# A change to a kernel

A Trainium2 kernel in raw Bass. Each change is traced through the code before it is run; then its result is given, and at the end why.

## The kernel

This version passes the check below. Parts that the changes do not touch are left out, as marked.

~~~python
# ... lines 1 to 7 stand in the diff
P = 128
NT = 16
BN = P * NT
GT = 8
ET = 8
HT = 4
D = 64
# ... lines 15 to 20 left out
class Sizes:
    def __init__(self, nodes, edges):
        self.nodes, self.edges = nodes, edges
        self.nb = -(-nodes // BN) + 1
        self.nb += self.nb % 2
        self.tiles = self.nb * NT
        self.etiles = self.nb * ET
        assert self.etiles * P >= edges
        self.ix_columns = -(-self.etiles // IX) * IX
        self.rows = self.nb * BN
        assert nodes < self.rows - BN
        self.pad_node = (self.nb - 1) * BN
        self.wide = -(-(self.tiles + NT) // P) * P
def build(nc, z, a, out):
    ctx = ExitStack()
    NB = z.nb
    def sb(name, shape, dt=F32):
        return ctx.enter_context(nc.sbuf_tensor(name, shape, dt))
    def dram(name, shape, dt=F32):
        return nc.dram_tensor(name, shape, dt).ap()
# ... lines 41 to 44 left out
    def kept(name):
        return f"{name}_{current[0]}" if name[0:2] == "g_" else name
    def S(name):
        if name in POOL_DMAS:
            key = kept(name)
            if key not in soft:
                soft[key] = ctx.enter_context(nc.semaphore(key))
            return soft[key]
        if name not in names:
            names[name] = sets[current[0]][len(names)]
        return names[name]
    def since(name):
        return base.get(kept(name), 0) if name in POOL_DMAS else first[0]
    def carry(name, count):
        base[kept(name)] = since(name) + count
# ... lines 60 to 67 left out
    def now(uses):
        return uses + (1 + first[0])
    def before(uses):
        return uses + first[0]
    def landed(name, uses, dmas=1):
        return uses * (16 * dmas) + (16 * dmas + since(name))
    s1_t, n1_t = dram("s1_t", [z.rows, H]), dram("n1_t", [z.rows, H])
    s2_t, n2_t = dram("s2_t", [z.rows, D]), dram("n2_t", [z.rows, D])
    x1_t, y1_t, y2_t = (dram(n, [z.rows, D]) for n in ("x1_t", "y1_t", "y2_t"))
# ... lines 77 to 82 stand in the diff
    def block_of(table, m, width):
        return table[bass.ds(m * BN, BN), :].rearrange("(p j) f -> p (j f)", p=P)
    src_ix = sb("src_ix", [P, z.ix_columns], I32)
    dst_ix = sb("dst_ix", [P, z.ix_columns], I32)
    dst_f = sb("dst_f", [P, z.etiles])
    window = sb("window", [P, 2, z.wide])
    slots = sb("slots", [1, 2, z.tiles], I32)
    flag = sb("flag", [1, 4], I32)
    deg = sb("deg", [P, z.tiles])
    invdeg = sb("invdeg", [P, z.tiles])
    dis = sb("dis", [P, z.tiles])
    ident = sb("ident", [P, P])
    iota = sb("iota", [P, P])
    eps_c = sb("eps_c", [P, 1])
    w0 = sb("w0", [P, H])
    w1 = sb("w1", [P, 2 * H])
    w2 = sb("w2", [P, H])
    wg1, wg2, wi1, wi2 = (sb(n, [P, P]) for n in ("wg1", "wg2", "wi1", "wi2"))
    wm1 = sb("wm1", [P, H])
    wm1e = sb("wm1e", [P, H])
    wm2 = sb("wm2", [P, P])
    wu1, wu2 = sb("wu1", [P, H]), sb("wu2", [P, P])
    b0c, bg1c, bi1c, bm1c, bu1c = (sb(n, [P, 1]) for n in ("b0c", "bg1c", "bi1c", "bm1c", "bu1c"))
    b1r, b2r, bg2r, bi2r, bm2r, bu2r = (
        sb(n, [P, w]) for n, w in (("b1r", H), ("b2r", D), ("bg2r", D), ("bi2r", D), ("bm2r", D), ("bu2r", D)))
    ps_all = ctx.enter_context(nc.psum_tensor("ps_all", [P, 8 * 512], F32))
    ps = [ps_all[:, 512 * i:512 * (i + 1)] for i in range(8)]
    def work(name, bytes_):
        return sb(name, [P, bytes_ // 4])
    HOT = 2 * 2 * GT * P
    RING_D, RING_H = RING * (D + 1), RING * H
    arena = sb("arena", [P, RING_D + 2 * HOT])
    ring = arena[:, 0:RING_H]
    load_a = [work(f"load_a{u}", NT * H * 4) for u in range(2)]
    load_b = [work(f"load_b{u}", NT * D * 4) for u in range(2)]
    store_a = [work(f"store_a{u}", NT * H * 4) for u in range(2)]
    store_b = [work(f"store_b{u}", NT * H * 4) for u in range(2)]
    tmp = [[work(f"tmp{k}{q}", 2048) for q in range(2)] for k in range(2)]
# ... lines 121 to 126 stand in the diff
    def setup():
        pro = ExitStack()
        def tb(name, shape, dt=F32):
            return pro.enter_context(nc.sbuf_tensor(name, shape, dt))
        E = z.etiles
        ring_i = ring[:, :].bitcast(I32)
        used = [0]
        def part(n, dt=I32):
# ... lines 135 to 137 left out
            return v if dt == I32 else v.bitcast(dt)
# ... lines 139 to 148 left out
        sc_i = tb("sc_i", [32, 6, 32], I32)
        viol = tb("viol", [P, 4])
        kw = tb("kw", [P, z.wide // P], I32)
        kw2 = tb("kw2", [P, z.wide // P], I32)
        tid = tb("tid", [P, z.wide // P])
        win_g = tb("win_g", [P, 2, 2, P], I32)
        win_f = tb("win_f", [P, 2, 2, P])
        iota_i = tb("iota_i", [P, P], I32)
        tid_i = tb("tid_i", [P, z.wide // P], I32)
        zero_i = tb("zero_i", [1, 2 * NT], I32)
        steps = E // CH
        NW = z.wide // P
        with nc.Block() as block:
            n_loads = [0]
            @block.sync
            def _(sp):
# ... lines 165 to 199 left out
                NR = z.tiles - NT
                sp.dma_start(win_d[NT:z.tiles], pref_d[0, 0:NR]).then_inc(S("tabs2"), 16)
                sp.dma_start(win_d[0:NT].rearrange("(o n) -> o n", o=1), zero_i[:, 0:NT]).then_inc(S("tabs2"), 16)
                for k in range(2):
                    sp.dma_start(slot_d[k, NT:z.tiles], pref_d[1 + k, 0:NR]).then_inc(S("tabs2"), 16)
                    sp.dma_start(slot_d[k:k + 1, 0:NT], zero_i[:, 0:NT]).then_inc(S("tabs2"), 16)
                left = z.wide - z.tiles
                for at in range(0, left, NT):
                    n = min(NT, left - at)
                    sp.dma_start(win_d[z.tiles + at:z.tiles + at + n].rearrange("(o n) -> o n", o=1), zero_i[:, 0:n]).then_inc(S("tabs2"), 16)
                sp.wait_ge(S("tabs2"), 16 * (6 + len(range(0, left, NT))))
# ... lines 211 to 217 left out
            def _(pool):
# ... lines 219 to 232 left out
                for c in range(NW):
                    if c >= 2:
                        pool.wait_ge(S("winf"), c - 1)
                    for k, ix in enumerate((kw, kw2)):
                        pool.indirect_dma_start(
                            out=win_g[:, c % 2, k, :], out_offset=None, in_=a["dst_rows"],
                            in_offset=bass.IndirectOffsetOnAxis(ap=ix[:, c:c + 1], axis=0)).then_inc(S(f"wing{c % 2}"), 16)
            @block.vector
            def _(ve):
# ... lines 242 to 262 left out
                step(V.tensor_scalar(tid[:, :], tid[:, :], float(-P), float(P * NT), ALU.mult, ALU.add))
# ... lines 264 to 308 left out
                step(V.tensor_scalar(sc[:, CC, :], sc[:, 11, :], float(z.tiles - NT), None, ALU.is_lt))
# ... lines 310 to 355 left out
    g_mask = sb("g_mask", [P, P])
    g_dst = sb("g_dst", [P, P], I32)
    g_small = sb("g_small", [P, 4])
    g_ix = sb("g_ix", [P, 3], I32)
    BIG = 1 << 22
    class General:
        def __init__(self, sums, width, table=None, direct=None):
            self.sums, self.width, self.table, self.direct = sums, width, table, direct
        def sync(self, sp):
            W = self.width
            sp.wait_ge(S("g_zero"), now(0))
            with sp.Fori(0, z.nb) as m:
                sp.dma_start(block_of(self.sums, m, W), store_a[0][:, 0:NT * W]).then_inc(S("g_cleared"), 16)
            def tile(m, t):
                k = m * ET + t
                sp.wait_ge(S("g_same"), before(k))
                sp.dma_start(g_dst[:, :], a["dst_rows"][bass.ds(k, 1), :].rearrange("o e -> (o e)").partition_broadcast(P)).then_inc(S("g_dst"), 16)
                if self.direct is not None:
                    sp.wait_ge(S("g_sum"), before(k))
                    block = self.direct[bass.ds(m * ET * P, ET * P), :].rearrange("(p t) f -> p t f", t=ET)
                    sp.dma_start(g_rows[:, 0:W], block[:, t, :]).then_inc(S("g_direct"), 16)
            with sp.Fori(0, NB) as m:
                for t in range(ET):
                    tile(m, t)
        def gpsimd(self, pool):
# ... lines 381 to 385 left out
            pool.wait_ge(S("g_cleared"), before(16 * z.nb))
            with pool.Fori(0, z.etiles) as k:
                pool.wait_ge(S("g_ix"), now(k))
                gate(pool)
                if self.table is not None:
                    pool.wait_ge(S("g_sum"), before(k))
                    gate(pool)
                    pool.indirect_dma_start(out=g_rows[:, 0:W], out_offset=None, in_=self.table,
                                            in_offset=bass.IndirectOffsetOnAxis(ap=g_ix[:, 0:1], axis=0)).then_inc(S("g_rows"), 16)
                pool.indirect_dma_start(out=g_old[:, 0:W], out_offset=None, in_=self.sums,
                                        in_offset=bass.IndirectOffsetOnAxis(ap=g_ix[:, 1:2], axis=0)).then_inc(S("g_old"), 16)
                pool.wait_ge(S("g_new"), now(k))
                gate(pool)
                pool.indirect_dma_start(out=self.sums, out_offset=bass.IndirectOffsetOnAxis(ap=g_ix[:, 2:3], axis=0),
                                        in_=g_new[:, 0:W], in_offset=None, bounds_check=z.rows - 1,
                                        oob_is_err=False).then_inc(S("g_put"), 16)
                pool.wait_ge(S("g_put"), landed("g_put", k))
                pool.sem_inc(S("g_stored"), 1)
            pool.sem_inc(S("g_all"), 1)
        def vector(self, ve):
            W = self.width
            V = nc.vector
            V.memset(store_a[0][:, 0:NT * W], 0.0).then_inc(S("g_zero"), 1)
# ... lines 409 to 411 left out
            with ve.Fori(0, z.etiles) as k:
# ... lines 413 to 420 left out
                V.tensor_scalar(g_same[:, :], g_dst[:, :], dst_f[:, bass.ds(k, 1)], None, ALU.is_equal).then_inc(S("g_same"), 1)
# ... lines 422 to 424 left out
                step(V.tensor_scalar(g_small[:, 1:2], dst_ix[:, bass.ds(k, 1)], 0.0, None, ALU.add))
                step(V.scalar_tensor_tensor(g_small[:, 2:3], g_small[:, 0:1], float(BIG), g_small[:, 1:2], ALU.mult, ALU.add))
                step(V.tensor_scalar(g_ix[:, 0:1], src_ix[:, bass.ds(k, 1)], 0.0, None, ALU.add))
                step(V.tensor_scalar(g_ix[:, 1:2], dst_ix[:, bass.ds(k, 1)], 0.0, None, ALU.add))
                V.tensor_copy(g_ix[:, 2:3], g_small[:, 2:3]).then_inc(S("g_ix"), 1)
                ve.wait_ge(S("g_sum"), now(k))
                ve.wait_ge(S("g_old"), landed("g_old", k))
                V.tensor_tensor(g_new[:, 0:W], ps[0][:, 0:W], g_old[:, 0:W], ALU.add).then_inc(S("g_new"), 1)
        def tensor(self, pe):
# ... lines 434 to 436 left out
            with pe.Fori(0, z.etiles) as k:
                pe.wait_ge(S("g_same"), now(k))
                pe.wait_ge(S("g_new"), before(k))
                if self.table is not None or self.direct is not None:
                    pe.wait_ge(S("g_rows" if self.direct is None else "g_direct"), landed("g_rows" if self.direct is None else "g_direct", k))
                pe.matmul(ps[0][:, 0:W], g_same[:, :], g_rows[:, 0:W], start=True, stop=True).then_inc(S("g_sum"), 1)
    def pass_over(p):
        if p.table is not None:
            for u in range(2):
                carry(f"rows{u}", 16 * ET * (NB // 2))
# ... lines 447 to 455 left out
    TURN = 4
    def bodies(eng, body, by=2, behind=2):
        n = (NB - behind) // by
        with eng.Fori(0, n) as it:
            for v in range(by):
                body(it * by + v, it * (by // 2) + v // 2, v % 2)
        for m in range(n * by, NB):
            body(m, m // 2, m % 2)
    def exists(m):
        return not isinstance(m, int) or m < NB
    def exists_before(m):
        return not isinstance(m, int) or m > 0
# ... lines 468 to 475 left out
    def gather_pool(pool, table, W, pitch, last_sum):
        def block(m, v, i, c):
            if v % 4 == 0:
                pool.wait_ge(S("ix"), landed("ix", c))
            if not isinstance(m, int) or m >= 2:
                pool.wait_ge(S(f"rows{v % 2}"), landed(f"rows{v % 2}", i - 1, ET))
            if not isinstance(m, int) or m >= RB:
                pool.wait_ge(S(last_sum), before(m - 5))
            gate(pool)
            for t in range(ET):
                at = v * ET + t
                pool.indirect_dma_start(
                    out=slot_rows(at, W, pitch), out_offset=None, in_=table,
                    in_offset=bass.IndirectOffsetOnAxis(ap=ix_now[:, at:at + 1], axis=0)).then_inc(S(f"rows{v % 2}"), 16)
        for m in range(min(RB, NB)):
            block(m, m, m // 2, m // 4)
        n = max(NB - RB, 0) // RB
# ... lines 493 to 496 left out
        for m in range((n + 1) * RB, NB):
            block(m, m % RB, m // 2, m // 4)
    def hot_matrices(at, q):
        return arena[:, at:at + HOT].rearrange("p (q k j n) -> p q k j n", q=2, k=2, j=GT)[:, q]
    def one_hots(ve, m, q, at):
        V = nc.vector
        V.tensor_tensor(hot_matrices(at, q),
# ... lines 504 to 509 stand in the diff
            return ap.rearrange("p (o w) -> p o w", o=1).to_broadcast([P, 2, W])
        places = [nc.values_load_multi_w_load_instructions(
            slots[0:1, k, bass.ds(m * NT + first, n)], engines=(mybir.EngineType.PE,), min_val=0, max_val=RING - 1,
            skip_runtime_bounds_check_because="the table holds remainders by RING")[1] for k in range(2)]
        for j in tiles:
            for k in range(2):
                rows = ring[:, bass.ds(places[k][j - first] * W, W)]
                wide = W == D and j % GT < GT - 1
                last = pe.matmul(out(j, 2) if wide else out(j, 1), hot_matrices(at, j // GT)[:, k, j % GT, :],
                                 both(rows) if wide else rows, start=(k == 0), stop=(k == 1))
        return last
    def group(ap, q, W=D):
        return ap[:, q * GT * W:(q + 1) * GT * W]
    def tiles3(ap, W=D):
        return ap.rearrange("p (j w) -> p j w", w=W)
    def per_node(table, m, q):
        return table[:, bass.ds(m * NT + q * GT, GT)].unsqueeze(2).to_broadcast([P, GT, D])
    def row(b, W=D, n=GT):
        return b[:, :].unsqueeze(1).to_broadcast([P, n, W])
    def general_sums(u, W):
        return ring[:, u * NT * H:u * NT * H + NT * W]
    def norm_center(ve, m, pre, act_groups=()):
# ... lines 532 to 540 left out
        for q in range(2):
            if q not in act_groups:
                ve.wait_ge(S(f"nm{q}"), now(m))
                V.tensor_tensor(tiles3(tmp[0][q][:, :]), tiles3(pre(q)),
                                stat[:, q, 1, :].unsqueeze(2).to_broadcast([P, GT, D]), ALU.add).then_inc(S(f"xc{q}"), 1)
    def norm_square(act, m, q, pre, by_act=False, adds=False):
        A = nc.scalar
        if by_act:
            act.wait_ge(S(f"nm{q}"), now(m))
            for j in range(GT):
                last = A.activation(store_a[1][:, (NT + q * GT + j) * D:(NT + q * GT + j + 1) * D], pre(q)[:, j * D:(j + 1) * D], ACT.Square,
                                    bias=stat[:, q, 1, j:j + 1], accum_out=stat[:, q, 2, j:j + 1])
            last.then_inc(S(f"vs{q}"), 1)
        elif adds:
            act.wait_ge(S(f"xc{q}"), now(m))
            act.wait_ge(S(f"sd{q}"), before(m))
            for j in range(GT):
# ... lines 558 to 568 left out
    def norm_apply(act, m, q, pre, to):
        act.wait_ge(S(f"shift{q}"), now(m))
        for j in range(GT):
# ... lines 572 to 574 left out
    def norm_var(ve, m, act_groups=()):
# ... lines 576 to 579 left out
    def norm_out(ve, m, to, act_groups=()):
# ... lines 581 to 586 left out
        for q in range(2):
# ... lines 588 to 590 left out
            else:
                V.tensor_tensor(tiles3(group(to, q)), tiles3(tmp[0][q][:, :]),
                                stat[:, q, 4, :].unsqueeze(2).to_broadcast([P, GT, D]), ALU.mult).then_inc(S(f"out{q}"), 1)
# ... lines 594 to 598 left out
    class Pass:
# ... lines 600 to 607 left out
        def load_block(self, sp, m, u):
            for table, buf, W in self.loads:
                sp.dma_start(buf[u][:, 0:NT * W], block_of(table, m, W)).then_inc(S(f"in{u}"), 16)
        def load_sums(self, sp, m, u):
            sp.dma_start(general_sums(u, self.W), block_of(self.gen.sums, m, self.W)).then_inc(S(f"sums{u}"), 16)
        def load_index(self, sp, c):
            sp.dma_start(ix_now[:, bass.ds((c % 2) * IX, IX)], src_ix[:, bass.ds(c * IX, IX)]).then_inc(S("ix"), 16)
        def sync_rows_first(self, sp):
            self.load_index(sp, 0)
        def sync_rows(self, sp, m, i, u, v):
            if v % 4 == 0 and exists(m + 4):
                c = m // 4 if isinstance(m, int) else self.chunk
                if not isinstance(m, int) or m > 0:
                    sp.wait_ge(S(self.last_sum), before(m))
                sp.wait_ge(S("ix"), landed("ix", c))
                self.load_index(sp, c + 1)
        def sync_loop(self, sp, windows):
            if windows:
                self.sync_rows_first(sp)
            for u in range(2):
# ... lines 628 to 633 stand in the diff
                    self.sync_rows(sp, m, i, u, v)
                if exists(m + 2):
                    for name in self.consumed:
                        sp.wait_ge(S(name), now(m))
                    self.load_block(sp, m + 2, u)
                    if not windows:
                        self.load_sums(sp, m + 2, u)
                for table, buf, W, signals in self.stores:
# ... lines 642 to 647 stand in the diff
                for v in range(4):
                    body(it * 4 + v, it * 2 + v // 2, v % 2, v)
            for m in range(n * 4, NB):
# ... lines 651 to 656 stand in the diff
            eng.wait_ge(S(f"put{u}"), before(i * 16 * len(self.stores)))
        def sums_here(self, ve, m, i, u, q, windows):
            if windows:
                ve.wait_ge(S(f"agg{q}"), now(m))
                return ps[q][:, 0:GT * D]
            ve.wait_ge(S(f"sums{u}"), landed(f"sums{u}", i))
            return group(general_sums(u, D), q)
        def rows_in(self, pe, i, u):
            pe.wait_ge(S(f"rows{u}"), landed(f"rows{u}", i, ET))
        def collect(self, pe, m, i, u, q):
            if not exists(m):
                return
            if q == 0:
                self.rows_in(pe, i, u)
            pe.wait_ge(S(f"hot{q}"), now(m))
            pe.wait_ge(S(f"mean{q}"), before(m))
            sums(pe, m, range(q * GT, q * GT + GT), lambda j, n: ps[q][:, (j % GT) * D:(j % GT + n) * D],
                 D, self.hot_at(u)).then_inc(S(f"agg{q}"), 1)
# ... lines 675 to 682 stand in the diff
                one_hots(ve, m, q, self.hot_at(u))
# ... lines 684 to 689 stand in the diff
            for q in range(2):
                self.hot_ahead(ve, m, u, q, windows)
        def take(self, ve, m, i, u, q, windows):
            pass
        def take_block(self, ve, m, i, u, windows):
            for q in range(2):
                self.take(ve, m, i, u, q, windows)
        def vector_loop(self, ve, windows):
            for m in range(self.ahead - 1):
                self.hots(ve, m, m, windows)
            self.take_block(ve, 0, 0, 0, windows)
# ... lines 701 to 707 stand in the diff
            if windows:
                for q in range(2):
                    self.collect(pe, 0, 0, 0, q)
            self.front(pe, 0, 0, 0, windows)
            bodies(pe, lambda m, i, u: self.tensor(pe, m, i, u, windows), by=TURN if windows else 2)
        def gpsimd_windows(self, pool):
            gather_pool(pool, self.table, self.W, self.pitch, self.last_sum)
        def emit(self):
            self.other = next_pass(self.number)
            with nc.Block() as block:
                @block.sync
                def _(sp):
                    def general():
                        self.gen.sync(sp)
                        sp.wait_ge(S("g_all"), now(0))
                        self.sync_loop(sp, False)
                    both_ways(sp, general, lambda: self.sync_loop(sp, True))
# ... lines 725 to 743 left out
    def pair_transposes(pe, src, bank):
        for r in range(GT // 2):
            last = pe.transpose(bank[:, r * P:(r + 1) * P], src[:, r * P:(r + 1) * P], ident[:, :])
        return last
    def pair_products(pe, lhs, w, bank):
        for r in range(GT // 2):
            last = pe.matmul(bank[:, r * P:(r + 1) * P], lhs[:, r * P:(r + 1) * P], w[:, :], start=True, stop=True)
        return last
    class Sage2(Pass):
# ... lines 753 to 755 left out
        def take_block(self, ve, m, i, u, windows):
            V = nc.vector
            if not exists(m):
# ... lines 759 to 770 left out
            norm_center(ve, m, pre_of)
        def vector(self, ve, m, i, u, windows):
            V = nc.vector
            self.stored(ve, i, u)
            norm_out(ve, m, store_a[u])
            self.take_block(ve, *later(m, i, u), windows)
            self.hots_ahead(ve, m, u, windows)
# ... lines 778 to 786 stand in the diff
            for q in range(2):
                act.wait_ge(S(f"tr{q}"), now(m))
                act.wait_ge(S(f"mm{q}"), before(m))
                nc.scalar.activation(tp[q][:, :], ps[2 + q], ACT.Copy).then_inc(S(f"ev{q}"), 1)
# ... lines 791 to 796 stand in the diff
                    self.collect(pe, *later(m, i, u), q)
        def tensor(self, pe, m, i, u, windows):
            for q in range(2):
                pe.wait_ge(S(f"out{q}"), now(m))
                pe.wait_ge(S(f"ev{q}"), before(m))
                pair_transposes(pe, group(store_a[u], q), ps[2 + q]).then_inc(S(f"tr{q}"), 1)
            for q in range(2):
# ... lines 804 to 807 left out
    class Gcn1(Pass):
# ... lines 809 to 811 left out
        def take_block(self, ve, m, i, u, windows):
            V = nc.vector
            if not exists(m):
# ... lines 815 to 828 left out
            self.stored(ve, i, u)
            for q in range(2):
                ve.wait_ge(S(f"mm{q}"), now(m))
                V.tensor_tensor(tiles3(group(store_b[u], q)), tiles3(ps[4 + q]), per_node(dis, m, q), ALU.mult).then_inc(S(f"y{q}"), 1)
        def scalar(self, act, m, i, u, windows):
            for q in range(2):
# ... lines 835 to 840 stand in the diff
            if windows:
                self.collect(pe, *later(m, i, u), 0)
            for q in range(2):
                pe.wait_ge(S(f"pre{q}"), now(m))
                pe.wait_ge(S(f"ev{q}"), before(m))
                pair_transposes(pe, tmp[1][q], ps[2 + q]).then_inc(S(f"tr{q}"), 1)
# ... lines 847 to 854 left out
    class Gcn2(Pass):
# ... lines 856 to 860 left out
        def take_block(self, ve, m, i, u, windows):
            V = nc.vector
            if not exists(m):
# ... lines 864 to 882 left out
        def vector(self, ve, m, i, u, windows):
            self.take_block(ve, *later(m, i, u), windows)
            if not exists(m + 1):
                norm_out(ve, m, None, (0, 1))
            self.hots_ahead(ve, m, u, windows)
        def scalar_loop(self, act, windows):
            for q in range(2):
                norm_square(act, 0, q, self.pre(0), True)
            super().scalar_loop(act, windows)
        def scalar(self, act, m, i, u, windows):
            norm_root(act, m)
            self.stored(act, i, u)
            for q in range(2):
                norm_apply(act, m, q, self.pre(u), store_a[u])
            if exists(m + 1):
                for q in range(2):
                    norm_square(act, m + 1, q, self.pre(1 - u), True)
# ... lines 900 to 908 left out
    class Gin(Pass):
# ... lines 910 to 912 left out
        def take(self, ve, m, i, u, q, windows):
            if not exists(m):
# ... lines 915 to 918 left out
            nc.vector.tensor_tensor(load_a[q][:, 0:GT * D], agg, group(load_b[u], q), ALU.add).then_inc(S(f"mean{q}"), 1)
# ... lines 920 to 935 left out
        def first_layer(self, act, m):
            if not exists(m):
                return
            for q in range(2):
                act.wait_ge(S(f"tr{q}"), now(m))
                act.wait_ge(S(f"hid{q}"), before(m))
                nc.scalar.activation(tp[q][:, :], ps[2 + q], ACT.Copy).then_inc(S(f"ev{q}"), 1)
            for q in range(2):
# ... lines 944 to 951 stand in the diff
                act.wait_ge(S(f"sum{q}"), now(m))
                nc.scalar.activation(tmp[1][q][:, :], tmp[0][q][:, :], ACT.Relu).then_inc(S(f"last{q}"), 1)
            for q in range(2):
# ... lines 955 to 960 stand in the diff
                pe.wait_ge(S(f"ev{q}"), before(m))
                pair_transposes(pe, load_a[q], ps[2 + q]).then_inc(S(f"tr{q}"), 1)
            for q in range(2):
                pe.wait_ge(S(f"ev{q}"), now(m))
                pe.wait_ge(S(f"relu{q}"), before(m))
                pe.matmul(ps[4 + q], wi1[:, :], tp[q][:, :], start=True, stop=True).then_inc(S(f"hid{q}"), 1)
# ... lines 967 to 982 left out
    class Chunks(Pass):
        last_sum = "agg3"
        hot_used = ("agg1", "agg3")
        def collect_chunk(self, pe, m, i, u, c):
            if not exists(m):
# ... lines 988 to 990 left out
            if c % 2 == 0:
                pe.wait_ge(S(f"hot{c // 2}"), now(m))
            pe.wait_ge(S(f"mean{c}"), before(m))
            W = self.pitch
            sums(pe, m, range(c * CT, c * CT + CT), lambda j, n: ps[c][:, (j % CT) * W:(j % CT + n) * W],
                 W, self.hot_at(u)).then_inc(S(f"agg{c}"), 1)
# ... lines 997 to 999 left out
    class Sage0(Chunks):
# ... lines 1001 to 1005 left out
        def load_block(self, sp, m, u):
            sp.dma_start(load_a[u][0:D, :], a["x_cols"][:, bass.ds(m * BN, BN)]).then_inc(S(f"in{u}"), 16)
        def take(self, ve, m, i, u, q, windows):
            if not exists(m):
                return
            V = nc.vector
            for c in (2 * q, 2 * q + 1):
                cols = lambda t: t[:, bass.ds(m * NT + c * CT, CT)]
# ... lines 1014 to 1019 left out
                else:
                    ve.wait_ge(S(f"sums{u}"), landed(f"sums{u}", i))
# ... lines 1022 to 1029 left out
        def vector_loop(self, ve, windows):
# ... lines 1031 to 1035 left out
            super().vector_loop(ve, windows)
# ... lines 1037 to 1040 left out
                V.tensor_tensor(tiles3(store_a[u][:, c * 512:(c + 1) * 512], H), tiles3(ps[7], H), row(b1r, H, CT), ALU.add).then_inc(S(f"s1{c}"), 1)
            self.stored(ve, i, u)
            for q in range(2):
                own(2 * q)
                self.hot_ahead(ve, m, u, q, windows)
                own(2 * q + 1)
                self.take(ve, *later(m, i, u), q, windows)
# ... lines 1048 to 1053 stand in the diff
            def evacuate(c):
                act.wait_ge(S(f"tr{c}"), now(m))
                A.activation(load_a[u][D:P, c * 512:(c + 1) * 512], ps[4][D:P, :], ACT.Copy).then_inc(S(f"ev{c}"), 1)
            def hidden(c):
                act.wait_ge(S(f"hid{c}"), now(m))
                act.wait_ge(S(f"nmm{(c + 2) % 4}"), now(m) if c >= 2 else before(m))
                A.activation(tp[c % 2][:, :], ps[5], ACT.Relu, bias=b0c[:, :]).then_inc(S(f"rel{c}"), 1)
            def neighbours(c):
                act.wait_ge(S(f"nmm{c}"), now(m))
                A.activation(store_b[u][:, c * 512:(c + 1) * 512], ps[6], ACT.Copy).then_inc(S(f"n1{c}"), 1)
            evacuate(0)
            for c in range(4):
                if c < 3:
                    evacuate(c + 1)
# ... lines 1068 to 1073 stand in the diff
                pe.wait_ge(S(f"{name}{(c + 3) % 4}"), now(m) if c else before(m))
            pe.wait_ge(S(f"rel{c}"), now(m))
            former("n1")
            tile_products(pe, tp[c % 2], w1[:, 0:H], ps[6])
            former("s1")
            tile_products(pe, tp[c % 2], w1[:, H:2 * H], ps[7]).then_inc(S(f"nmm{c}"), 1)
# ... lines 1080 to 1082 left out
        def front(self, pe, m, i, u, windows):
            if not exists(m):
# ... lines 1085 to 1114 left out
    class Sage1(Chunks):
# ... lines 1116 to 1122 left out
        def take(self, ve, m, i, u, q, windows):
            if not exists(m):
                return
            self.inputs_in(ve, i, u)
            for c in (2 * q, 2 * q + 1):
# ... lines 1128 to 1130 left out
                else:
                    ve.wait_ge(S(f"sums{u}"), landed(f"sums{u}", i))
                    agg = general_sums(u, H)[:, c * 512:(c + 1) * 512]
                ve.wait_ge(S(f"tr{c}"), before(m))
                for r in range(CT):
                    last = nc.vector.scalar_tensor_tensor(
                        tmp[c % 2][q][:, r * P:(r + 1) * P], agg[:, r * P:(r + 1) * P],
                        invdeg[:, bass.ds(m * NT + c * CT + r, 1)], load_a[u][:, (c * CT + r) * P:(c * CT + r + 1) * P],
# ... lines 1139 to 1149 left out
        def scalar(self, act, m, i, u, windows):
            A = nc.scalar
            self.stored(act, i, u)
            def hidden(c):
                act.wait_ge(S(f"tr{c}"), now(m))
                act.wait_ge(S(f"mm{c}"), before(m))
                A.activation((tp, tq)[c // 2][c % 2][:, :], ps[4 + c % 2], ACT.Relu).then_inc(S(f"rel{c}"), 1)
            def neighbours(c):
                act.wait_ge(S(f"s2{c}"), now(m))
                A.activation(tiles3(store_b[u][:, c * 256:(c + 1) * 256]), tiles3(ps[6 + c % 2], H)[:, :, D:H], ACT.Copy).then_inc(S(f"n2{c}"), 1)
            hidden(0)
            hidden(1)
            neighbours(0)
            neighbours(1)
            hidden(2)
            hidden(3)
            neighbours(2)
            neighbours(3)
# ... lines 1168 to 1181 left out
    class Messages(Pass):
        def emit(self):
            other = next_pass(self.number)
            gathered = store_a
            with nc.Block() as block:
                @block.sync
                def _(sp):
                    start_at_one(sp, other)
                    def general():
                        def index(c):
                            for buf, ix in ((ix_now, src_ix), (ix_dst, dst_ix)):
                                sp.dma_start(buf[:, bass.ds((c % 2) * IX, IX)], ix[:, bass.ds(c * IX, IX)]).then_inc(S("ix"), 16)
                        def edges(m, u):
                            sp.dma_start(load_a[u][0:DE, 0:ET * P], a["edge_cols"][:, bass.ds(m * ET * P, ET * P)]).then_inc(S(f"in{u}"), 16)
# ... lines 1196 to 1199 left out
                        def body(m, i, u, v, c):
                            if v % 4 == 0 and exists(m + 4):
                                sp.wait_ge(S("tr1"), before(m))
                                sp.wait_ge(S("ix"), landed("ix", c, 2))
                                index(c + 1)
                            if exists(m + 2):
# ... lines 1206 to 1208 left out
                            sp.dma_start(msg_t[bass.ds(m * ET * P, ET * P), :].rearrange("(p t) f -> p (t f)", p=P),
                                         store_b[u][:, 0:ET * D]).then_inc(S(f"put{u}"), 16)
                        n = (NB - 2) // 4
# ... lines 1212 to 1214 left out
                        for m in range(n * 4, NB):
                            body(m, m // 2, m % 2, m, m // 4)
                        for u in range(2):
                            sp.wait_ge(S(f"put{u}"), before(16 * (NB // 2)))
                    both_ways(sp, general, lambda: None)
                @block.gpsimd
                def _(pool):
                    def general():
                        def body(m, v, c):
                            if v % 4 == 0:
                                pool.wait_ge(S("ix"), landed("ix", c, 2))
                            for h in range(2):
                                pool.wait_ge(S(f"tr{h}"), before(m))
                                gate(pool)
                                for t in range(HT):
                                    for k, ix in enumerate((ix_now, ix_dst)):
                                        to, at = t * P + k * D, v * ET + h * HT + t
                                        pool.indirect_dma_start(
                                            out=gathered[h][:, to:to + D], out_offset=None, in_=x3_t,
                                            in_offset=bass.IndirectOffsetOnAxis(ap=ix[:, at:at + 1], axis=0)).then_inc(S(f"pair{h}"), 16)
                        if NB >= RB:
                            with pool.Fori(0, NB // RB) as it:
                                for v in range(RB):
                                    body(it * RB + v, v, it * 2 + v // 4)
                        for m in range(NB // RB * RB, NB):
# ... lines 1240 to 1242 left out
                def _(ve):
                    def general():
# ... lines 1245 to 1252 left out
                        bodies(ve, body)
                    both_ways(ve, general, lambda: None)
                @block.scalar
                def _(act):
                    def general():
                        def body(m, i, u):
                            for h in range(2):
                                act.wait_ge(S(f"tr{h}"), now(m))
                                nc.scalar.activation(tp[h][:, :], ps[h], ACT.Copy).then_inc(S(f"ev{h}"), 1)
# ... lines 1262 to 1264 left out
                        bodies(act, body)
                    both_ways(act, general, lambda: None)
                @block.tensor
                def _(pe):
                    def general():
                        def body(m, i, u):
                            for h in range(2):
                                pe.wait_ge(S(f"pair{h}"), landed(f"pair{h}", m, 2 * HT))
                                pe.wait_ge(S(f"ev{h}"), before(m))
                                tile_transposes(pe, gathered[h], ps[h]).then_inc(S(f"tr{h}"), 1)
                            pe.wait_ge(S(f"in{u}"), landed(f"in{u}", i))
# ... lines 1276 to 1284 left out
                        bodies(pe, body)
                    both_ways(pe, general, lambda: None)
    class Update(Pass):
# ... lines 1288 to 1290 left out
        MINE = GT * P
        def pairs(self, u, h):
            return store_a[h][:, NT * D + u * 512:NT * D + (u + 1) * 512]
# ... lines 1294 to 1297 left out
        def wait_former(self, eng, signal, kind, c, m, windows):
            s = c % 2
            if kind == "m":
                eng.wait_ge(S(f"m{signal}{s}"), before(m + 2))
                if not isinstance(m, int) or m > 0:
# ... lines 1303 to 1305 left out
            elif windows and exists(m + 2):
# ... lines 1307 to 1309 left out
        def load_index(self, sp, c):
            for buf, ix in ((ix_now, src_ix), (ix_dst, dst_ix)):
                sp.dma_start(buf[:, bass.ds((c % 2) * IX, IX)], ix[:, bass.ds(c * IX, IX)]).then_inc(S("ix"), 16)
        def load_edges(self, sp, n, u):
            sp.dma_start(self.edges(u)[0:DE, :], a["edge_cols"][:, bass.ds(n * ET * P, ET * P)]).then_inc(S(f"edges{u}"), 16)
# ... lines 1315 to 1321 left out
        def sync_rows(self, sp, m, i, u, v):
            if exists(m + 3):
                sp.wait_ge(S("mhid1"), now(m + 1))
                self.load_edges(sp, m + 3, 1 - u)
            if v % 4 == 0 and exists(m + 4):
                c = m // 4 if isinstance(m, int) else self.chunk
                sp.wait_ge(S("agg1"), before(m))
                sp.wait_ge(S("ix"), landed("ix", c, 2))
                self.load_index(sp, c + 1)
        def gpsimd_windows(self, pool):
            def block(m, v, i, c):
                u = v % 2
                if v % 4 == 0:
                    pool.wait_ge(S("ix"), landed("ix", c, 2))
                if not isinstance(m, int) or m >= 2:
                    pool.wait_ge(S(f"pair{u}"), landed(f"pair{u}", i - 1, 2 * ET))
# ... lines 1338 to 1340 left out
                for h in range(2):
                    for t in range(HT):
                        for k, ix in enumerate((ix_now, ix_dst)):
                            to, at = t * P + k * D, v * ET + h * HT + t
                            pool.indirect_dma_start(
                                out=self.pairs(u, h)[:, to:to + D], out_offset=None, in_=x3_t,
                                in_offset=bass.IndirectOffsetOnAxis(ap=ix[:, at:at + 1], axis=0)).then_inc(S(f"pair{u}"), 16)
            for m in range(min(RB, NB)):
                block(m, m, m // 2, m // 4)
            n = max(NB - RB, 0) // RB
# ... lines 1351 to 1354 left out
            for m in range((n + 1) * RB, NB):
                block(m, m % RB, m // 2, m // 4)
        def message(self, ve, m, h):
            n = m + 2
            ve.wait_ge(S(f"mmm{h}"), now(n))
            nc.vector.tensor_tensor(tiles3(ring[:, bass.ds((n % RB) * (ET * D) + h * HT * D, HT * D)]),
                                    tiles3(ps[6 + h], P)[:, :, 0:D], row(bm2r, D, HT), ALU.add).then_inc(S(f"msum{h}"), 1)
        def messages(self, ve, m, windows):
            if windows and exists(m + 2):
                for h in range(2):
                    self.message(ve, m, h)
        def take(self, ve, m, i, u, q, windows):
            if not exists(m):
# ... lines 1368 to 1372 left out
        def vector_loop(self, ve, windows):
# ... lines 1374 to 1382 left out
            bodies(ve, lambda m, i, u: self.vector(ve, m, i, u, windows), by=TURN if windows else 2, behind=4)
# ... lines 1384 to 1404 left out
        def own(self, act, m, i, u):
            if not exists(m):
                return
            self.inputs_in(act, i, u)
            for q in range(2):
                for s in range(2):
                    act.wait_ge(S(f"utr{s}"), before(m * 2))
                nc.scalar.activation(tiles3(load_a[q][:, 0:self.MINE], P)[:, :, 0:D], tiles3(group(load_b[u], q)), ACT.Copy).then_inc(S(f"own{q}"), 1)
        def turned(self, act, kind, c, m, windows):
# ... lines 1414 to 1416 left out
            nc.scalar.activation(tp[s][:, :], ps[2 + s], ACT.Copy).then_inc(S(f"{kind}ev{s}"), 1)
# ... lines 1418 to 1422 left out
        def message_units(self, act, m, windows):
            if windows and exists(m + 2):
# ... lines 1425 to 1428 left out
        def scalar_loop(self, act, windows):
            for m in (-2, -1):
                self.message_units(act, m, windows)
            self.own(act, 0, 0, 0)
            self.message_units(act, 0, windows)
            bodies(act, lambda m, i, u: self.scalar(act, m, i, u, windows), by=TURN if windows else 2, behind=4)
        def scalar(self, act, m, i, u, windows):
            self.turned(act, "u", 0, m, windows)
            for c in range(4):
                if c < 3:
                    self.turned(act, "u", c + 1, m, windows)
                self.bent(act, "u", c, m, windows)
            self.own(act, *later(m, i, u))
            self.message_units(act, m + 1, windows)
            for q in range(2):
                norm_square(act, m, q, pre_of)
            norm_root(act, m)
        def turn(self, pe, kind, c, m, i, u, windows):
            n, s = self.use(kind, c, m), c % 2
            if kind == "m":
                pe.wait_ge(S(f"pair{u}"), landed(f"pair{u}", i + 1, 2 * ET))
# ... lines 1450 to 1456 left out
        def hidden(self, pe, kind, c, m, i, u, windows):
# ... lines 1458 to 1460 left out
            if kind == "m":
                pe.wait_ge(S(f"edges{u}"), landed(f"edges{u}", i + 1))
# ... lines 1463 to 1474 left out
        def collect(self, pe, m, i, u, q):
            if not exists(m):
# ... lines 1477 to 1479 left out
            pe.wait_ge(S(f"hot{q}"), now(m))
            pe.wait_ge(S(f"mean{q}"), before(m))
            sums(pe, m, range(q * GT, q * GT + GT), lambda j, n: ps[q][:, (j % GT) * D:(j % GT + n) * D],
                 D, self.hot_at(u)).then_inc(S(f"agg{q}"), 1)
        def tensor_loop(self, pe, windows):
# ... lines 1485 to 1494 left out
            bodies(pe, lambda m, i, u: self.tensor(pe, m, i, u, windows), by=TURN if windows else 2)
        def tensor(self, pe, m, i, u, windows):
            both = windows and exists(m + 2)
# ... lines 1498 to 1545 left out
    class Degrees(Pass):
        loads = ()
        stores = ()
        def emit(self):
            other = next_pass(self.number)
            with nc.Block() as block:
                @block.sync
                def _(sp):
                    start_at_one(sp, other)
                    def general():
                        self.gen.sync(sp)
                        sp.wait_ge(S("g_all"), now(0))
                        with sp.Fori(0, NB) as m:
                            sp.wait_ge(S("deg"), before(m))
                            self.load_sums(sp, m, 0)
                        sp.wait_ge(S("deg"), now(NB - 1))
# ... lines 1562 to 1566 left out
                def _(ve):
                    def general():
                        self.gen.vector(ve)
                        with ve.Fori(0, NB) as m:
                            ve.wait_ge(S("sums0"), landed("sums0", m))
                            nc.vector.tensor_scalar(deg[:, bass.ds(m * NT, NT)], tiles3(general_sums(0, D))[:, :, 0], 0.0, None, ALU.add).then_inc(S("deg"), 1)
# ... lines 1573 to 1593 left out
def kernel(**inputs):
# ... lines 1595 to 1602 left out
    x_rows = np.ascontiguousarray(x_pad.reshape(z.nb, NT, P, D).transpose(0, 2, 1, 3)).reshape(z.rows, D)
    x_cols = np.ascontiguousarray(x_pad.T)
    src_pad = np.zeros(E, np.int32)
    src_pad[:z.edges] = src
    dst_pad = np.full(E + P, z.pad_node, np.int32)
# ... lines 1608 to 1623 left out
    got = np.asarray(r.results[0]["out"]).reshape(z.nb, P, NT, D).transpose(0, 2, 1, 3).reshape(z.rows, D)
    return np.ascontiguousarray(got[BN:BN + z.nodes])
~~~

## The check

Each version is built for the chip and then run in the instruction-level simulator with its race detector on. The run must end, and the outputs must be finite and agree with the reference within bounds. A version can fail by a data race, a semaphore race, a deadlock, NaN or inf, wrong values, a read of memory that it has not written, or a refusal by the build. The simulator fills memory that was never written with NaN and refuses most reads of bytes that still belong to an earlier tile.

## Change 1, to the kernel above

~~~diff
--- before.py
+++ after.py
@@ -1,7 +1,7 @@
 import concourse.bass as bass
 from concourse import mybir
 from contextlib import ExitStack
-F32, BF16, I32 = mybir.dt.float32, mybir.dt.bfloat16, mybir.dt.int32
+F32, BF16, I32, U8 = mybir.dt.float32, mybir.dt.bfloat16, mybir.dt.int32, mybir.dt.uint8
 ALU = mybir.AluOpType
 ACT = mybir.ActivationFunctionType
 AX = mybir.AxisListType
@@ -77,6 +77,7 @@
     x2_t, x3_t = dram("x2_t", [z.rows, D]), dram("x3_t", [z.rows, D])
     msg_t = dram("msg_t", [z.etiles * P, D])
     sums_t, sums2_t = dram("sums_t", [z.rows, D]), dram("sums2_t", [z.rows, H])
+    hot_d = dram("hot_d", [z.nb * P, 2 * GT * NT * P // GT], U8)
     win_d = dram("win_d", [z.wide], I32)
     slot_d = dram("slot_d", [2, z.wide], I32)
     pref_d = dram("pref_d", [3, 32 * 32], I32)
@@ -121,6 +122,7 @@
     tp = [work(f"tp{q}", 2048) for q in range(2)]
     tq = [work(f"tq{q}", 2048) for q in range(2)]
     stat = sb("stat", [P, 2, 6, GT])
+    bytes8 = [sb(f"bytes8_{u}", [P, HOT], U8) for u in range(2)]
     sq = [work(f"sq{q}", 2048) for q in range(2)]
     ix_now = sb("ix_now", [P, 2 * IX], I32)
     ix_dst = sb("ix_dst", [P, 2 * IX], I32)
@@ -504,6 +506,10 @@
                         iota[:, :].unsqueeze(1).unsqueeze(1).to_broadcast([P, 2, GT, P]),
                         window[:, :, bass.ds(m * NT + q * GT, GT)].unsqueeze(3).to_broadcast([P, 2, GT, P]),
                         ALU.is_equal).then_inc(S(f"hot{q}"), 1)
+    def kept_matrices(u, q):
+        return bytes8[u][:, :].rearrange("p (q k j n) -> p q k j n", q=2, k=2, j=GT)[:, q]
+    def kept_block(m):
+        return hot_d[bass.ds(m * P, P), :]
     def sums(pe, m, tiles, out, W, at):
         first, n = tiles[0], len(tiles)
         def both(ap):
@@ -628,6 +634,8 @@
                 self.load_block(sp, u, u)
                 if not windows:
                     self.load_sums(sp, u, u)
+            if windows and self.from_kept:
+                self.load_kept_first(sp)
             start_at_one(sp, self.other)
             def body(m, i, u, v):
                 if windows:
@@ -642,6 +650,8 @@
                     for name in signals:
                         sp.wait_ge(S(name), now(m))
                     sp.dma_start(block_of(table, m, W), buf[u][:, 0:NT * W]).then_inc(S(f"put{u}"), 16)
+                if windows:
+                    self.sync_hot(sp, m, i, u)
             n = (NB - 4) // 4
             with sp.Fori(0, n) as it:
                 self.chunk = it
@@ -651,6 +661,9 @@
                 body(m, m // 2, m % 2, m)
             for u in range(2):
                 sp.wait_ge(S(f"put{u}"), before(16 * len(self.stores) * (NB // 2)))
+        def sync_hot(self, sp, m, i, u):
+            if self.from_kept:
+                self.load_kept_next(sp, m, u)
         def inputs_in(self, eng, i, u):
             eng.wait_ge(S(f"in{u}"), landed(f"in{u}", i, len(self.loads)))
         def stored(self, eng, i, u):
@@ -675,8 +688,9 @@
         def hot_at(self, u):
             return RING_D + u * HOT if self.double else RING_H
         hot_used = ("agg0", "agg1")
+        from_kept = False
         def hot(self, ve, m, u, q, windows):
-            if windows and exists(m):
+            if windows and exists(m) and not self.from_kept:
                 back = 2 if self.double else 1
                 if not isinstance(m, int) or m >= back:
                     ve.wait_ge(S(self.hot_used[q]), before(m + (1 - back)))
@@ -684,6 +698,29 @@
         def hots(self, ve, m, u, windows):
             for q in range(2):
                 self.hot(ve, m, u, q, windows)
+        def load_kept(self, sp, m, u):
+            sp.dma_start(bytes8[u][:, :], kept_block(m)).then_inc(S(f"kept{u}"), 16)
+        def load_kept_first(self, sp):
+            for m in range(4):
+                if m >= 2:
+                    for q in range(2):
+                        sp.wait_ge(S(f"hot{q}"), now(m - 2))
+                self.load_kept(sp, m, m % 2)
+        def load_kept_next(self, sp, m, u):
+            if exists(m + 4):
+                for q in range(2):
+                    sp.wait_ge(S(f"hot{q}"), now(m + 2))
+                self.load_kept(sp, m + 4, u)
+        def widen(self, act, m, i, u, windows):
+            if not windows or not exists(m):
+                return
+            act.wait_ge(S(f"kept{u}"), landed(f"kept{u}", i))
+            for q in range(2):
+                if not isinstance(m, int) or m >= 2:
+                    act.wait_ge(S(self.hot_used[q]), before(m - 1))
+                nc.scalar.activation(hot_matrices(self.hot_at(u), q), kept_matrices(u, q), ACT.Copy).then_inc(S(f"hot{q}"), 1)
+        def widen_ahead(self, act, m, i, u, windows):
+            self.widen(act, m + 3, i + 1 + u, 1 - u, windows)
         def hot_ahead(self, ve, m, u, q, windows):
             self.hot(ve, m + self.ahead, (u + self.ahead) % 2, q, windows)
         def hots_ahead(self, ve, m, u, windows):
@@ -701,7 +738,8 @@
             self.hots(ve, self.ahead - 1, (self.ahead - 1) % 2, windows)
             bodies(ve, lambda m, i, u: self.vector(ve, m, i, u, windows), by=TURN if windows else 2)
         def scalar_loop(self, act, windows):
-            bodies(act, lambda m, i, u: self.scalar(act, m, i, u, windows), by=TURN if windows else 2)
+            bodies(act, lambda m, i, u: self.scalar(act, m, i, u, windows), by=TURN if windows else 2,
+                   behind=4 if self.from_kept else 2)
         def front(self, pe, m, i, u, windows):
             pass
         def tensor_loop(self, pe, windows):
@@ -778,9 +816,13 @@
             for q in range(2):
                 ve.wait_ge(S(f"mm{q}"), now(m))
                 V.tensor_tensor(tiles3(group(store_b[u], q)), tiles3(ps[4 + q]), per_node(dis, m, q), ALU.mult).then_inc(S(f"y{q}"), 1)
+        from_kept = True
         def scalar_loop(self, act, windows):
+            for m in range(2):
+                self.widen(act, m, 0, m, windows)
             for q in range(2):
                 norm_square(act, 0, q, pre_of, adds=True)
+            self.widen(act, 2, 1, 0, windows)
             super().scalar_loop(act, windows)
         def scalar(self, act, m, i, u, windows):
             norm_root(act, m)
@@ -791,6 +833,7 @@
             if exists(m + 1):
                 for q in range(2):
                     norm_square(act, m + 1, q, pre_of, adds=True)
+            self.widen_ahead(act, m, i, u, windows)
         def front(self, pe, m, i, u, windows):
             if windows:
                 for q in range(2):
@@ -835,6 +878,12 @@
                 act.wait_ge(S(f"tr{q}"), now(m))
                 act.wait_ge(S(f"mm{q}"), before(m))
                 nc.scalar.activation(tp[q][:, :], ps[2 + q], ACT.Relu, bias=bg1c[:, :]).then_inc(S(f"ev{q}"), 1)
+            self.widen_ahead(act, m, i, u, windows)
+        from_kept = True
+        def scalar_loop(self, act, windows):
+            for m in range(3):
+                self.widen(act, m, m // 2, m % 2, windows)
+            super().scalar_loop(act, windows)
         def front(self, pe, m, i, u, windows):
             if not exists(m):
                 return
@@ -944,8 +993,12 @@
                 act.wait_ge(S(f"hid{q}"), now(m))
                 act.wait_ge(S(f"mm{q}"), before(m))
                 nc.scalar.activation(tq[q][:, :], ps[4 + q], ACT.Relu, bias=bi1c[:, :]).then_inc(S(f"relu{q}"), 1)
+        from_kept = True
         def scalar_loop(self, act, windows):
+            for m in range(2):
+                self.widen(act, m, 0, m, windows)
             self.first_layer(act, 0)
+            self.widen(act, 2, 1, 0, windows)
             super().scalar_loop(act, windows)
         def scalar(self, act, m, i, u, windows):
             for q in range(2):
@@ -955,6 +1008,7 @@
                 norm_square(act, m, q, pre_of)
             self.first_layer(act, m + 1)
             norm_root(act, m)
+            self.widen_ahead(act, m, i, u, windows)
         def tensor(self, pe, m, i, u, windows):
             for q in range(2):
                 pe.wait_ge(S(f"mean{q}"), now(m))
@@ -1048,6 +1102,23 @@
         def scalar_loop(self, act, windows):
             nc.scalar.activation(stat[:, 1, 4, 0:1], eps_c[:, :], ACT.Relu)
             super().scalar_loop(act, windows)
+        def hot(self, ve, m, u, q, windows):
+            if windows and (not isinstance(m, int) or 2 <= m < NB):
+                ve.wait_ge(S(f"narrow{q}"), before(m - 1))
+            super().hot(ve, m, u, q, windows)
+        def narrow(self, act, m, i, u, q):
+            act.wait_ge(S(f"hot{q}"), now(m))
+            act.wait_ge(S(f"stow{u}"), before(i * 16))
+            nc.scalar.activation(kept_matrices(u, q), hot_matrices(self.hot_at(u), q), ACT.Copy).then_inc(S(f"narrow{q}"), 1)
+        def sync_hot(self, sp, m, i, u):
+            for q in range(2):
+                sp.wait_ge(S(f"narrow{q}"), now(m))
+            sp.dma_start(kept_block(m), bytes8[u][:, :]).then_inc(S(f"stow{u}"), 16)
+        def sync_loop(self, sp, windows):
+            super().sync_loop(sp, windows)
+            if windows:
+                for u in range(2):
+                    sp.wait_ge(S(f"stow{u}"), before(16 * (NB // 2)))
         def scalar(self, act, m, i, u, windows):
             A = nc.scalar
             self.stored(act, i, u)
@@ -1068,6 +1139,8 @@
                 hidden(c)
                 if c >= 1:
                     neighbours(c - 1)
+                if windows and c in (1, 3):
+                    self.narrow(act, m, i, u, c // 2)
             neighbours(3)
         def products(self, pe, m, c):
             def former(name):
~~~

### Trace

1. Hunks in order.
 - The header adds `U8`.
 - DRAM `hot_d` is [nb*128, 4096] U8, since 2*8*16*128/8 = 4096.
 - SBUF gains two `bytes8` tiles [128, HOT] U8.
 - `kept_matrices` and `kept_block` are views.
 - `sync_loop` gains `load_kept_first` before `start_at_one`, and `sync_hot` after the stores.
 - `hot` is disabled under `from_kept`.
 - `load_kept*` use `kept0/1`; `widen` signals `hot0/1` from the scalar engine.
 - `scalar_loop` uses behind=4 when kept.
 - Sage2, Gcn1 and Gin set `from_kept` and call `widen`.
 - Sage0 narrows into `bytes8` (`narrow0/1`) and stores it (`stow0/1`).

2. Shapes. HOT = 2*2*8*128 = 4096. `bytes8` viewed as (q k j n) is 2*2*8*128 = 4096, and a `kept_block` row is 4096 bytes. Each q slice is 2048 elements on both sides, with dims p, k, j, n, the rank `one_hots` already writes. A U8 operand in SBUF may start at any byte. The matrices hold only 0 and 1, so U8 carries them exactly, provided the cast is plain; ScalarE computes in fp32. The Trainium skill does not list a U8 output for ACTIVATE, but nothing restricts it in SBUF. PSUM's 4-byte write rule is not involved.

3. Space. Growth is 2*4096 B = 8 KiB per partition. Node count and `RING` are not printed, so the total cannot be formed. The printed work buffers leave an impression of tens of KiB spare for small graphs, which stays a residual risk. The number of semaphores per set is also unseen; Sage0 gains four names and the kept passes gain two.

4. Sage0, `narrow` against `hot`. Is `before(m - 1)` enough? With two buffers, hot(m) overwrites hot(m-2). `before(m-1)` demands m-1 signals, so narrow(0..m-2) are done: for m=2, one signal, block 0; for m=7, six signals, through block 5. With one buffer it would be one short. `double` is unseen, but Sage0 gathers rows of the input, D wide, and `RING_D = RING * (D + 1)` is sized for such a pitch; the guard `2 <= m < NB` fits two buffers. Nothing printed shows one buffer.

5. Sage0, `bytes8`. `narrow` waits `hot{q}` now(m) and `stow{u}` before(16*i). Block 4 (u=0, i=2) waits 32 increments: the stores of blocks 0 and 2 landed. The store waits for both `narrow{q}` now(m). Only one store per `stow{u}` is in flight, so the 16-fold partial counts cannot mix. The end waits 16*(NB/2) for each u, so `hot_d` has landed before the pass ends.

6. Could Sage0 deadlock? Vector block m does own(0), then hot(m+ahead, 0), which waits for narrow0. For ahead=2 that is narrow0(m). The scalar engine reaches it after hidden(1) and neighbours(0). These need tr2, hid1 and nmm0 of m, and nmm3 of m-1. `products(1)` on PE may need s1 of chunk 0, already given by own(0). For q=1, narrow1(m) needs hidden(3) and neighbours(2), thus nmm2, whose `former("s1")` needs own(1), before own(2) on the vector queue. No required item lies behind the vector wait in the printed code.

7. Would ahead=3 break this? The prologue would then wait narrow1(0) before own(1), a cycle. But `vector_loop` uses `bodies` with behind=2 and TURN=4: with NB=4k+2 the last looped m is NB-3, and m+3 = NB would be a nonexistent block. With ahead=2 in Sage0, as in step 6, the cycle is absent.

8. `load_kept_first` at a reader. Loads 0 and 1 go at once. Load 2 waits for `hot{q}` now(0), load 3 for now(1). Does the scalar engine provide them without help? Sage2 and Gin widen 0 and 1 as their first instructions; Gcn1 widens 0, 1, 2. Only widen(2) needs agg(0) (`before(1)`), which PE collects first after hot(0) and the rows; `load_block` and the index load were issued earlier by sync. `start_at_one` takes `self.other`, the next pass's set; its body is left out.

9. Steady state. Sync body m waits hot(m+2), then loads m+4 into `bytes8[u]`, so the last reader of that buffer is complete. `kept{u}` again has one DMA in flight. Indices: widen(m+3) has index (m+3)//2; for m=4, u=0, i=2 that is 3 = i+1; for m=5, u=1, i=2 it is 4 = i+1+u. Buffer 1-u matches the parity.

10. Ends. Scalar loop n=(NB-4)//4 gives looped m ≤ NB-5, so m+3 ≤ NB-2. Sync loop likewise gives m+4 ≤ NB-1. Static tails test `exists`. The non-window branch by=2, behind=4 reaches m ≤ NB-5 too.

11. Overwrite of the hot arena: widen(m) waits `hot_used[q]` before(m-1), meaning agg(m-2) done. For m=5, four sums, block 3, same buffer. That needs `double`, plausible for these D-wide passes.

12. Deadlock in readers. Scalar(m) ends with widen(m+3), which needs agg(m+1) and load m+3. PE collects m+1 by the end of tensor(m); its waits are the rows of m+1, hot(m+1), given by scalar(m-2), and mean(m). Load m+3 is issued in sync body m-1, which waits stores of m-1 and hot(m+1). Neither lies behind widen(m+3). In Gin, `first_layer(m + 1)` already needed agg(m+1).

13. Removed vector one-hots: PE previously waited on a vector signal in `hot{q}`, which also ordered older vector reads. PSUM reuse of ps[0/1] has its own line, `pe.wait_ge(S(f"mean{q}"), before(m))`; transposes wait `ev`. For ps[4+q] in Gin, `relu{q}` is waited. In Sage2 the lines of the second product (804 to 807) are left out, so whether they wait for `y` is not visible. `Gcn2`, `Sage1` and `Update` keep vector one-hots.

14. Weighing. No printed line gives a race, a cycle or an unwritten read. The riskiest new access is `bytes8[u]` being reloaded; `sp.wait_ge(S(f"hot{q}"), now(m + 2))` closes it. The remaining risks are unseen: `double`, semaphore set size, space, and orders carried by the old hot signal. The forecast is a pass.

Verdict before the run: it passes the check (chance of passing: 75 in 100).

### Result

The version passed the check. It also gave the right result on a Trainium2 chip.

## Why change 1 passed

A near version deadlocked:

~~~text
DeadlockException: Deadlock detected!
simulate(): machine quiescent with 9 timeline(s) still parked — deadlock:
  The program has branches, so an instruction said to be still to come may never run.
  Core 0: ACT is stuck at I-14939 (EventSemaphore, just before kernel.py:721): set1_18 (Sem196) is 401 and must be >= 417. PE I-24109 (Matmult, kernel.py:524) would add 1, but comes 801 instructions after I-17142, where PE is stuck; 15 more instructions would add to it.
[cut]
~~~

From that version to this one:

~~~diff
--- before.py
+++ after.py
@@ -2,5 +2,5 @@
 from concourse import mybir
 from contextlib import ExitStack
-F32, BF16, I32, F8 = mybir.dt.float32, mybir.dt.bfloat16, mybir.dt.int32, mybir.dt.float8e4
+F32, BF16, I32, U8 = mybir.dt.float32, mybir.dt.bfloat16, mybir.dt.int32, mybir.dt.uint8
 ALU = mybir.AluOpType
 ACT = mybir.ActivationFunctionType
@@ -78,5 +78,5 @@
     msg_t = dram("msg_t", [z.etiles * P, D])
     sums_t, sums2_t = dram("sums_t", [z.rows, D]), dram("sums2_t", [z.rows, H])
-    hot_d = dram("hot_d", [z.nb * P, 2 * GT * NT * P // GT], F8)
+    hot_d = dram("hot_d", [z.nb * P, 2 * GT * NT * P // GT], U8)
     win_d = dram("win_d", [z.wide], I32)
     slot_d = dram("slot_d", [2, z.wide], I32)
@@ -123,5 +123,5 @@
     tq = [work(f"tq{q}", 2048) for q in range(2)]
     stat = sb("stat", [P, 2, 6, GT])
-    bytes8 = [sb(f"bytes8_{u}", [P, HOT], F8) for u in range(2)]
+    bytes8 = [sb(f"bytes8_{u}", [P, HOT], U8) for u in range(2)]
     sq = [work(f"sq{q}", 2048) for q in range(2)]
     ix_now = sb("ix_now", [P, 2 * IX], I32)
@@ -739,5 +739,6 @@
             bodies(ve, lambda m, i, u: self.vector(ve, m, i, u, windows), by=TURN if windows else 2)
         def scalar_loop(self, act, windows):
-            bodies(act, lambda m, i, u: self.scalar(act, m, i, u, windows), by=TURN if windows else 2)
+            bodies(act, lambda m, i, u: self.scalar(act, m, i, u, windows), by=TURN if windows else 2,
+                   behind=4 if self.from_kept else 2)
         def front(self, pe, m, i, u, windows):
             pass
@@ -1109,5 +1110,5 @@
             act.wait_ge(S(f"hot{q}"), now(m))
             act.wait_ge(S(f"stow{u}"), before(i * 16))
-            nc.scalar.activation(kept_matrices(u, q), hot_matrices(self.hot_at(u), q), ACT.Copy, saturate=False).then_inc(S(f"narrow{q}"), 1)
+            nc.scalar.activation(kept_matrices(u, q), hot_matrices(self.hot_at(u), q), ACT.Copy).then_inc(S(f"narrow{q}"), 1)
         def sync_hot(self, sp, m, i, u):
             for q in range(2):
~~~

The place most likely to break is the lookahead at the tail of the scalar loop. `widen_ahead` calls `self.widen(act, m + 3, ...)`, and inside `Fori` the test `exists(m)` is true for any symbolic block, so only the loop bound protects it. That bound is `behind=4 if self.from_kept else 2`.

The near version lacked it. Its ACT timeline waits for 417 on a semaphore that is 401. As `landed(f"kept{u}", i)` with a base of 1, 401 is 1 + 16*25 and 417 is i = 25. This fits `kept0` after 25 loads, hence likely NB = 50.

With behind=2, n = 48//4 = 12 and the loop reaches m = 47. There u = 1 and i = 23, so it widens block 50 on buffer 0 with index 25. `load_kept_next` never loads block 50, and ACT parks. The PE matmuls that "would add" are likely another pass's use of the reused semaphore.

With behind=4, n = 46//4 = 11, so looped m ends at 43 and widens at most block 46. Blocks 44 to 49 are plain integers, and `not exists(m)` drops 50 and above. The rule comes from the code. The pairing with `kept0` rests on the arithmetic and on the site: counted from the diff's hunk headers, line 721 is the activation in `widen`, and of the two waits before it only the one on `kept{u}` counts in sixteens. The near version also had F8 and `saturate=False`, but its message concerns a wait, not a value.

The trace in hindsight. The forecast was right. Step 10 decided it, by bounding the loop so that m+3 stays within NB-2. Step 7 had already stated the hazard: behind=2 with NB=4k+2 looks up block NB, which is exactly the near failure. The last step named another access, the reload of `bytes8[u]`, as riskiest. Steps 3, 4 and 11 rested on unprinted sizes and `double`; steps 6, 8 and 13 on left-out product and `start_at_one` lines. The pass, in the simulator and on a chip, settles the doubts about space, the semaphore set, the U8 output of ACTIVATE and the missing vector signal, for this input.

To carry over. When a body in a runtime loop gains a lookahead of k blocks and its existence test is true for symbolic indices, compute the last looped index from the real step and `behind`. Check that this index plus k is still a block whose load is issued.
